# A change to a kernel

A Trainium2 kernel in raw Bass. Each change is traced through the code before it is run; then its result is given, and at the end why.

## The inputs

The reference program's inputs, by name, type and shape:

~~~text
x: float32 [3125, 128]
src: int32 [53125]
dst: int32 [53125]
edge_attr_32: float32 [53125, 32]
L0_gnn_Wq: float32 [128, 128]
L0_gnn_bq: float32 [128]
L0_gnn_Wk: float32 [128, 128]
L0_gnn_bk: float32 [128]
L0_gnn_Wv: float32 [128, 128]
L0_gnn_bv: float32 [128]
L0_gnn_We: float32 [32, 8]
L0_gnn_be: float32 [8]
L0_gnn_Wo: float32 [128, 128]
L0_gnn_bo: float32 [128]
L1_gnn_W: float32 [128, 128]
L1_gnn_b: float32 [128]
~~~

## The kernel

This version passes the check below. Parts that the changes do not touch are left out, as marked.

~~~python
from contextlib import ExitStack
import numpy as np
import concourse.bass as bass
from concourse import mybir
F32 = mybir.dt.float32
BF16 = mybir.dt.bfloat16
F16 = mybir.dt.float16
I32 = mybir.dt.int32
ALU = mybir.AluOpType
ACT = mybir.ActivationFunctionType
AX_X = mybir.AxisListType.X
P = 128
N = 3125
NT = 25
NPAD = NT * P
E = 53125
T = 13
GE = P * T
GROUPS = -(-E // GE)
H = 8
DH = 16
D = 128
EF = 32
C = H * (DH + 1)
HT = H * T
BIG = -1.0e30
EPS_LN = 1e-5
ATANH_MAX = 1.0 - 1e-5
SERIES_BELOW = 0.125
HI, LO = 50, 64
PCH = 5
CH = [(0, 4), (4, 8), (8, 12), (12, 13)]
NCH = len(CH)
TA = CH[2][1]
HALF = 7
TB = CH[2][0]
LASTCUT = 3
TV = T - 2
class Steps:
    def __init__(self, nc, eng, sem, base):
        self.nc, self.eng, self.sem, self.base, self.k = nc, eng, sem, base, 0
    def mark(self, ins):
        self.k += 1
        ins.then_inc(self.sem, 1)
    def sync(self):
        self.eng.wait_ge(self.sem, self.base + self.k)
    def then(self, ins):
        self.mark(ins)
        self.eng.wait_ge(self.sem, self.base + self.k)
    def check(self, total):
        assert self.k == total, (self.k, total)
def wait_apart(eng, sem, value, passed):
    if not isinstance(value, int):
        value = eng.to_reg(value)
    eng.wait_ge(*passed)
    eng.wait_ge(sem, value)
NA = 11
NB = 5
N1 = 17
DG = GROUPS // 2
W = 32
T1 = T + 2
T2 = 2 * T - T1
MORE = T1 - T
# ... lines 65 to 67 left out
EB = 512 // NT
ROWS = ROW0[-1] + W
CB = -(-ROWS // EB)
BANK_ROWS = [(max(ROWS - EB * (CB - k), 0), ROWS - EB * (CB - k - 1)) for k in range(CB)]
COVER = [min(t for t in range(T1) if ROW0[t] <= e0 and ROW0[t] + W >= e1) for e0, e1 in BANK_ROWS]
TOUCH = [[t for t in range(T1) if ROW0[t] < e1 and ROW0[t] + W > e0] for e0, e1 in BANK_ROWS]
COUNT_ORDER = [sorted([(k, t) for k in range(CB) for t in TOUCH[k] if max(t, COVER[k]) == now],
                      key=lambda kt: (kt[0], kt[1] != COVER[kt[0]], kt[1])) for now in range(T1)]
LAST = [[t for now in COUNT_ORDER for k, t in now if k == bank][-1] for bank in range(CB)]
FINISHED = [k for now in COUNT_ORDER for k, t in now if t == LAST[k]]
assert FINISHED == list(range(CB))
FREED = [1 + max(k for k in range(CB) if t in TOUCH[k]) for t in range(T1)]
ROUND = 12582912.0
SC = H + C + 1
TILES = GROUPS * T
DQ = 104
NE = 14
NN = 2
NE1 = 1
NN1 = 13
def rsqrt(link, y, v, t):
    nc_v = link.nc.vector
    then = link.then
    then(nc_v.tensor_scalar(y.bitcast(I32), v.bitcast(I32), 1, None, ALU.logical_shift_right))
    then(nc_v.tensor_scalar(y.bitcast(I32), y.bitcast(I32), -1.0, float(0x5F3759DF), ALU.mult, ALU.add))
    for _ in range(3):
        then(nc_v.tensor_tensor(t, y, y, ALU.mult))
        then(nc_v.scalar_tensor_tensor(out=t, in0=t, scalar=-0.5, in1=v, op0=ALU.mult, op1=ALU.mult))
        then(nc_v.scalar_tensor_tensor(out=y, in0=t, scalar=1.5, in1=y, op0=ALU.add, op1=ALU.mult))
def build(nc, x, src_t, dst_t, dst_before, dst_after, dst_first, dst_run, src_run, attr, wqkv, bqkv, we, be, wo, bo, w1t, b1,
          ident_in, iota_in, imj_in, out):
    q_tab = nc.dram_tensor("q_tab", (NPAD, D), F32, kind="Internal").ap()
    kv_tab = nc.dram_tensor("kv_tab", (NPAD, 2 * D), F32, kind="Internal").ap()
    x2_tab = nc.dram_tensor("x2_tab", (NPAD, D + 1), F32, kind="Internal").ap()
    hs_tab = nc.dram_tensor("hs_tab", (NPAD, D), F32, kind="Internal").ap()
    dinv_tab = nc.dram_tensor("dinv_tab", (NPAD, 1), F32, kind="Internal").ap()
    od_tab = nc.dram_tensor("od_tab", (NPAD, 1), F32, kind="Internal").ap()
    state_tab = nc.dram_tensor("state_tab", (NPAD, SC), F32, kind="Internal").ap()
    sum_tab = nc.dram_tensor("sum_tab", (NPAD, D), F32, kind="Internal").ap()
    line_tab = nc.dram_tensor("line_tab", (2 * GROUPS, P), BF16, kind="Internal").ap()
    late_src = nc.dram_tensor("late_src", (DG, GE), I32, kind="Internal").ap()
    late_dst = nc.dram_tensor("late_dst", (DG, GE), I32, kind="Internal").ap()
    dloc_tab = nc.dram_tensor("dloc_tab", (TILES, P), BF16, kind="Internal").ap()
    with ExitStack() as ctx:
        def sb(name, shape, dt=F32):
            return ctx.enter_context(nc.sbuf_tensor(name, shape, dt))
        def pb(name, shape, dt=F32):
            return ctx.enter_context(nc.psum_tensor(name, shape, dt))
        def sem(name):
            return ctx.enter_context(nc.semaphore(name))
# ... lines 118 to 176 left out
        S = sb("S", [P, 2, T, P])
        ST = sb("ST", [P, 2, T, P])
# ... lines 179 to 194 left out
        R = sb("R", [P, 2, C + 1])
# ... lines 196 to 228 left out
        def place(tile, at, n=DG * T1):
            return tile[:, at * DG * T1:at * DG * T1 + n]
        def runs(words):
            return words.rearrange("p (g t) -> p g t", g=DG)
# ... lines 233 to 246 left out
        def oh_key(t):
            at = t % 8 * NT * W
            return oh_keys[t // 8][:, at:at + NT * W]
# ... lines 250 to 276 left out
        ps_f = pb("ps_f", [P, 512])
# ... lines 278 to 317 left out
        s_od = sem("s_od")
# ... lines 319 to 350 left out
        s_agn = sem("s_agn")
        s_agTp = sem("s_agTp")
# ... lines 353 to 411 left out
        def node_rows(tab):
            return tab.rearrange("(p n) d -> p n d", n=NT)
# ... lines 414 to 417 left out
        def h1_of(i):
            bank = [ps_q[0], ps_q[1], ps_s[0], ps_s[1], ps_b, ps_r, turned[1]][i // 4]
            return bank[:, i % 4 * D:(i % 4 + 1) * D]
        def bank_rows(k):
            w = BANK_ROWS[k][1] - BANK_ROWS[k][0]
            return count_banks[k][:, 0:NT * w].rearrange("p (h e) -> p h e", e=w)
        def known(g):
            return isinstance(g, int)
        def orderly(eng, passed):
            wait_apart(eng, s_orderly, 1, passed)
            return eng.to_reg(eng.value_load(orderly_i[0:1, 0:1], min_val=0, max_val=1))
        @block.sync
        def _(sp):
# ... lines 431 to 467 left out
            def base_of(g):
                return sp.value_load(base_i[0:1, g:g + 1] if known(g) else base_i[0:1, bass.ds(g, 1)],
                                     min_val=0, max_val=N - P)
            def load_dloc(g, b):
                if not (known(g) and g < 2):
                    wait_apart(sp, s_st, g - 1, (s_base, 1))
                sp.dma_start(dloc_b[:, b, :], dloc_tab.rearrange("(g t) p -> g (t p)", t=T)[bass.ds(g, 1), :]
                             .partition_broadcast(P)).then_inc(s_dlocb[b], 16)
            def load_edges(g, b):
                if not (known(g) and g < 2):
                    wait_apart(sp, s_bias, g - 1, (s_base, 1))
                sp.dma_start(attr_s[:, b, 0:3, :],
                             attr[bass.ds(g, 1), 0:3 * P, :].rearrange("o (k p) e -> p (o k) e", p=P)).then_inc(s_attr[b], 16)
                sp.dma_start(attr_s[0:EF, b, 3, :],
                             attr[bass.ds(g, 1), 3 * P:T * EF, :].rearrange("o p e -> p (o e)")).then_inc(s_attr[b], 16)
                w = base_of(g)
                if not (known(g) and g < 2):
                    wait_apart(sp, s_qt, NCH * (g - 1), (s_base, 1))
                sp.dma_start(qwin[:, b, :], q_tab[bass.ds(w, P), :]).then_inc(s_qwin[b], 16)
            def load_nodes(g, b):
                w = base_of(g)
                if not (known(g) and g < 2):
                    wait_apart(sp, s_x2, 2 * g - 2, (s_base, 1))
                sp.dma_start(xwin[:, b, 0:D], x[bass.ds(w, P), :]).then_inc(s_xwin[b], 16)
            def store_nodes(g, b):
                w = base_of(g)
                wait_apart(sp, s_x2, 2 * g + 2, (s_base, 1))
                if not (known(g) and g == 0):
                    wait_apart(sp, s_x2st, 16 * g, (s_base, 1))
                sp.dma_start(x2_tab[bass.ds(w, P), :], x2[:, b, :]).then_inc(s_x2st, 16)
            def load_late():
                sp.wait_ge(s_flat, 32)
                for rest, more, flat in ((src_rest, src_more, late_src), (dst_rest, dst_more, late_dst)):
                    sp.dma_start(rest[:], flat[:, MORE * P:].rearrange("n (p t) -> p n t", t=T2)).then_inc(s_more, 16)
                    with nc.allow_non_contiguous_dma("one edge to a partition"):
                        for k in range(MORE):
                            sp.dma_start(more[:, :, k], flat[:, P * k:P * (k + 1)].rearrange("n p -> p n")).then_inc(s_more, 16)
            for flat, edges in ((late_src, src_i), (late_dst, dst_i)):
                sp.dma_start(flat.rearrange("n (p t) -> p n t", t=T), edges[:, 1::2, :]).then_inc(s_flat, 16)
            in_order = orderly(sp, (s_base, 1))
            with sp.If_eq(in_order, 1):
# ... lines 509 to 523 left out
                load_late()
                def turn(g, b, more=True):
                    if more:
                        load_dloc(g + 1, 1 - b)
                    load_edges(g, b)
                    store_nodes(g - 2, b)
                    load_nodes(g, b)
# ... lines 531 to 575 left out
            def load_window(g, b):
                w = base_of(g)
                if not (known(g) and g < 2):
                    wait_apart(sp, s_y1, g - 1, (s_base, 1))
                sp.dma_start(xwin[:, b, 0:D], x2_tab[bass.ds(w, P), 0:D]).then_inc(s_xw1[b], 16)
                sp.dma_start(xwin[:, b, D:D + 1], dinv_tab[bass.ds(w, P), :]).then_inc(s_xw1[b], 16)
            def store_out(g, b):
                w = base_of(g)
                wait_apart(sp, s_y1, g + 1, (s_base, 1))
                if not (known(g) and g == 0):
                    wait_apart(sp, s_yst, 16 * g, (s_base, 1))
                sp.dma_start(out[bass.ds(w, P), :], y_out[:, b, :]).then_inc(s_yst, 16)
            with sp.If_eq(in_order, 1):
                load_window(0, 0)
                load_window(1, 1)
                with sp.Fori(1, GROUPS // 2) as n:
                    for b in range(2):
                        store_out(2 * n + b - 2, b)
# ... lines 594 to 597 left out
            with sp.Else():
# ... lines 599 to 602 left out
                def node_tile(n, rows=P):
                    sp.dma_start(e_old[:, 0:D], sum_tab[bass.ds(n * P, P), :]).then_inc(s_n_got1, 16)
                    sp.dma_start(xwin[:, 0, 0:D], x2_tab[bass.ds(n * P, P), 0:D]).then_inc(s_n_got1, 16)
                    sp.dma_start(xwin[:, 0, D:D + 1], dinv_tab[bass.ds(n * P, P), :]).then_inc(s_n_got1, 16)
                    wait_apart(sp, s_n_y1, n + 1, (s_base, 1))
                    sp.dma_start(out[bass.ds(n * P, rows), :], y_out[0:rows, 0, :]).then_inc(s_n_put1, 16)
                    wait_apart(sp, s_n_put1, 16 * n + 16, (s_base, 1))
                with sp.Fori(0, NT - 1) as n:
                    node_tile(n)
                node_tile(NT - 1, N - (NT - 1) * P)
        @block.gpsimd
        def _(pool):
            nc.gpsimd.memset(we4[:], 0.0).then_inc(s_pool0, 1)
            pool.wait_ge(s_pool0, 1)
            def tables():
                pool.wait_ge(s_kvt[0], 16 * 4)
                pool.wait_ge(s_kvt[1], 16 * 2)
            def at(j):
                return bass.IndirectOffsetOnAxis(ap=e_idx[:, j:j + 1], axis=0)
            def gather(g, b):
                wait_apart(pool, s_idx, g + 1, (s_pool0, 1))
                for c, (t0, t1) in enumerate(CH):
                    if c in (0, 2) and not (known(g) and g < 2):
                        wait_apart(pool, s_wv, 2 * g - 3 + c // 2, (s_pool0, 1))
                    for t in range(t0, t1):
                        if t == HALF:
                            wait_apart(pool, s_kv[b][c], 32 * (g - b) + 16 * (t - t0), (s_pool0, 1))
                        pool.indirect_dma_start(out=kv[:, b, t, :], out_offset=None, in_=kv_tab,
                                                in_offset=bass.IndirectOffsetOnAxis(ap=idx[:, b, t:t + 1], axis=0))\
                            .then_inc(s_kv[b][c], 16)
            in_order = orderly(pool, (s_pool0, 1))
            with pool.If_eq(in_order, 1):
                tables()
                gather(0, 0)
                gather(1, 1)
                with pool.Fori(1, GROUPS // 2) as n:
                    gather(2 * n, 0)
                    gather(2 * n + 1, 1)
            with pool.Else():
# ... lines 642 to 644 left out
                pool.wait_ge(s_e_init, 16 * (NT + 1))
                with pool.Fori(0, TILES) as k:
                    wait_apart(pool, s_e_idx, 2 * k + 2, (s_pool0, 1))
                    for i, (rows, tab, j) in enumerate(((e_query, q_tab, 0), (e_kv, kv_tab, 1), (e_old, state_tab, 0),
# ... lines 649 to 655 left out
            def gather1(n, j):
                wait_apart(pool, s_idx1, n + 1, (s_pool0, 1))
                if not (known(n) and n < 2):
                    wait_apart(pool, s_agg1, 2 * n - 2, (s_pool0, 1))
                for t in range(T2):
                    if t == HALF2:
                        wait_apart(pool, s_g1[j], 8 * T2 * (n - j) + 16 * t, (s_pool0, 1))
                    pool.indirect_dma_start(out=kv[:, j, t, 0:D], out_offset=None, in_=hs_tab,
                                            in_offset=bass.IndirectOffsetOnAxis(ap=idx[:, j, t:t + 1], axis=0))\
                        .then_inc(s_g1[j], 16)
            with pool.If_eq(in_order, 1):
                gather1(0, 0)
                gather1(1, 1)
                with pool.Fori(1, DG // 2) as m:
                    gather1(2 * m, 0)
                    gather1(2 * m + 1, 1)
            with pool.Else():
                pool.wait_ge(s_e_init1, 16 * NT)
                with pool.Fori(0, TILES) as k:
                    wait_apart(pool, s_e_idx1, 2 * k + 2, (s_pool0, 1))
                    pool.indirect_dma_start(out=e_kv[:, 0:D], out_offset=None, in_=hs_tab, in_offset=at(1)).then_inc(s_e_got1[0], 16)
# ... lines 677 to 682 left out
        def _(dve):
            V = nc.vector
# ... lines 685 to 693 left out
            def set_idx(g, b, ready):
                V.tensor_copy(idx[:, b, :], src_i[:, g, :] if known(g) else
                              src_i[:, bass.ds(g, 1), :].rearrange("p g t -> p (g t)")).then_inc(ready, 1)
            def stats(st, arrived):
                for c in range(NT // PCH):
                    dve.wait_ge(arrived[c], 16)
                    for i in range(PCH * c, PCH * c + PCH):
                        st.mark(V.bn_stats(st6[:, i, :], xt[:, i, 0:D]))
                    if c:
                        for i in range(PCH * (c - 1), PCH * c):
                            st.mark(V.bn_aggr(mv[:, i, :], st6[:, i, :]))
                    st.sync()
                for i in range(NT - PCH, NT):
                    st.mark(V.bn_aggr(mv[:, i, :], st6[:, i, :]))
                st.sync()
# ... lines 709 to 724 left out
            def qkv_tile(i):
                c = i // PCH
                dve.wait_ge(s_qkvp, i + 1)
                if i % PCH == 0 and c >= 2:
                    dve.wait_ge(s_tab[c % 2], 16 * (c // 2))
                    dve.wait_ge(s_kvt[c % 2], 16 * (c // 2))
                V.scalar_tensor_tensor(out=qkv[:, c % 2, i % PCH, :], in0=qkv_banks[i % 4][:, 0:3 * D], scalar=rs_a[:, i:i + 1],
                                       in1=bqkv_s[:], op0=ALU.mult, op1=ALU.add).then_inc(s_qkv, 1)
# ... lines 733 to 824 left out
            def col(tile, g):
                return tile[:, g:g + 1] if known(g) else tile[:, bass.ds(g, 1)]
            def col3(tile, g):
                return (tile[:, g:g + 1, :] if known(g) else tile[:, bass.ds(g, 1), :]).rearrange("p g t -> p (g t)")
            def shift_matrix(g, b, used, ready):
                if not (known(g) and g < 2):
                    dve.wait_ge(used, g - 1)
                V.tensor_scalar(shift[:, b, :], imj[:], col(delta, g), None, ALU.is_equal).then_inc(ready, 1)
            def edge_one_hots(g, b, ready, t0):
                V.tensor_tensor(S[:, b, t0:T, :], col3(dloc, g)[:, t0:T].unsqueeze(2).to_broadcast([P, T - t0, P]),
                                iota[:].unsqueeze(1).to_broadcast([P, T - t0, P]), ALU.is_equal).then_inc(ready, 1)
            def row_one_hots(g, b):
                dve.wait_ge(s_dlocb[b], 16 * ((g - b) // 2 + 1) if known(g) else (g + (2 - b)) * 8)
                if not (known(g) and g < 2):
                    dve.wait_ge(s_qt, NCH * (g - 1))
                V.tensor_scalar(ST[:, b].rearrange("p t e -> p (t e)"), dloc_b[:, b, :], imj[:, 0:1], None, ALU.is_equal)\
                    .then_inc(s_st, 1)
# ... lines 842 to 846 left out
            pre.then(V.tensor_copy(hi_f[:], part_i))
            pre.then(V.tensor_scalar(part_i, src_i[:], LO - 1, None, ALU.bitwise_and))
            pre.then(V.tensor_copy(lo_f[:], part_i))
            pre.mark(V.memset(od_s[:], 0.0))
            def source_one_hots(g, b, parts=(0, 1)):
                if 0 in parts and not (known(g) and g < 2):
                    dve.wait_ge(s_hist, g - 1)
                for i in parts:
                    oh, part, m = ((oh_hi, hi_f, HI), (oh_lo, lo_f, LO))[i]
                    V.tensor_tensor(oh[:, b], col3(part, g).unsqueeze(1).to_broadcast([P, m, T]),
                                    rep_hi[:, 0:m, :], ALU.is_equal).then_inc(s_oh, 1)
            def add_counts(g):
                dve.wait_ge(s_hist, g + 1)
                if not (known(g) and g == 0):
                    dve.wait_ge(s_od, g)
                V.tensor_tensor(od_s[:], od_s[:], ps_f[0:HI, 3 * D:3 * D + LO], ALU.add).then_inc(s_od, 1)
            def flat(tile):
                return tile[:].rearrange("p h t -> p (h t)")
            def reset8(tile, g):
                return (tile[:, g:g + 1] if known(g) else tile[:, bass.ds(g, 1)]).rearrange("p g h t -> p (g h t)")
            def lines(g):
                return (line[:, g:g + 1, :] if known(g) else line[:, bass.ds(g, 1), :]).rearrange("p g t -> p (g t)")
            def mask8(tile, g):
                return col3(tile, g).unsqueeze(1).to_broadcast([P, H, T])
            def scores(g, b, st, more):
                def product(c):
                    t0, t1 = CH[c]
                    w = t1 - t0
                    dve.wait_ge(s_kv[b][c], 16 * w * ((g - b) // 2 + 1) if known(g) else (g + (2 - b)) * (8 * w))
                    dve.wait_ge(s_qt, NCH * g + c + 1)
                    if c >= 2:
                        st.sync()
                    V.tensor_tensor(prod[:, c % 2, 0:w, :], kv[:, b, t0:t1, 0:D],
                                    ps_q[c % 2][:, 0:w * D].rearrange("p (t d) -> p t d", d=D), ALU.mult).then_inc(s_prod, 1)
                def per_head(c):
                    t0, t1 = CH[c]
                    dve.wait_ge(s_prod, NCH * g + c + 1)
                    st.mark(V.tensor_reduce(sc[:, :, t0:t1].rearrange("p h t -> p t h"),
                                            prod[:, c % 2, 0:t1 - t0, :].rearrange("p t (h d) -> p t h d", d=DH),
                                            AX_X, ALU.add))
                product(0)
                if more:
                    row_one_hots(g + 1, 1 - b)
                for c in range(NCH):
                    if c + 1 < NCH:
                        product(c + 1)
                    per_head(c)
                st.sync()
                dve.wait_ge(s_bias, g + 1)
                V.tensor_tensor(sc[:], sc[:], p_bias.rearrange("p (t h) -> p h t", h=H), ALU.add).then_inc(s_sc, 1)
                if more:
                    source_one_hots(g + 1, 1 - b, (0,))
                dve.wait_ge(s_sc, g + 1)
                if known(g) and g == 0:
                    dve.wait_ge(s_reset8, 2 * H)
                    dve.wait_ge(s_line, 16)
                V.tensor_tensor_scan(out=flat(f1), data0=reset8(fwd_reset8, g), data1=flat(sc), initial=BIG,
                                     op0=ALU.add, op1=ALU.max).then_inc(s_v1, 1)
                if more:
                    source_one_hots(g + 1, 1 - b, (1,))
            def scan_partitions(g, b, st):
                dve.wait_ge(s_v1T, g + 1)
                if not (known(g) and g < 2):
                    dve.wait_ge(s_cfT, g - 1)
                st.mark(V.tensor_copy(c1[:, b, 0:1], c1[:, 1 - b, P:P + 1]))
                V.tensor_tensor_scan(out=c1[:, b, 1:P + 1], data0=lines(g), data1=p_v1, initial=c1[:, 1 - b, P:P + 1],
                                     op0=ALU.add, op1=ALU.max).then_inc(s_cf, 1)
            def backward(g, b, st):
                dve.wait_ge(s_cfT, g + 1)
                st.then(V.tensor_tensor(tmp8[:], mask8(fwd_mask, g), p_c1.unsqueeze(2).to_broadcast([P, H, T]), ALU.add))
                st.then(V.tensor_tensor(f2[:], f1[:], tmp8[:], ALU.max))
                V.tensor_tensor_scan(out=flat(bx)[:, ::-1], data0=reset8(bwd_reset8, g), data1=flat(f2)[:, ::-1],
                                     initial=BIG, op0=ALU.add, op1=ALU.max).then_inc(s_v2, 1)
            def first_row(g, st):
                if not (known(g) and g == 0):
                    dve.wait_ge(s_rc, g)
                st.mark(V.tensor_scalar(isf[:], iota[0:H, :], col(ofirst[0:H], g), None, ALU.is_equal))
            def scan_partitions_back(g, b, st):
                dve.wait_ge(s_v2T, g + 1)
                V.tensor_tensor_scan(out=c2[:, 0:P][:, ::-1], data0=lines(g + GROUPS), data1=p_v2[:, ::-1],
                                     initial=BIG, op0=ALU.add, op1=ALU.max).then_inc(s_cb, 1)
                dve.wait_ge(s_cb, g + 1)
                st.then(V.tensor_tensor(dfac[:], c1[:, b, 0:1], c2[:, 0:1], ALU.subtract))
                V.tensor_scalar(dfac[:], dfac[:], 0.0, None, ALU.min).then_inc(s_dfac, 1)
            def shifted(g, b, st):
                dve.wait_ge(s_cbT, g + 1)
                st.then(V.tensor_tensor(tmp8[:], mask8(bwd_mask, g), p_c2.unsqueeze(2).to_broadcast([P, H, T]), ALU.add))
                st.then(V.tensor_tensor(tmp8[:], bx[:], tmp8[:], ALU.max))
                V.tensor_tensor(z[:], sc[:], tmp8[:], ALU.subtract).then_inc(s_z, 1)
            def factor(g):
                dve.wait_ge(s_fac, g + 1)
                V.scalar_tensor_tensor(out=facd[:], in0=ident[0:H, 0:H], scalar=fac[:], in1=ident[0:H, 0:H],
                                       op0=ALU.mult, op1=ALU.subtract).then_inc(s_facd, 1)
            def weigh(g, b):
                dve.wait_ge(s_p, g + 1)
                w4 = wv[:, :, 0:C].rearrange("p t (h e) -> p t h e", e=DH + 1)
                for t0, t1 in ((0, TB), (TB, T)):
                    V.tensor_tensor(w4[:, t0:t1, :, 0:DH], kv[:, b, t0:t1, D:2 * D].rearrange("p t (h d) -> p t h d", d=DH),
                                    w4[:, t0:t1, :, DH:DH + 1].to_broadcast([P, t1 - t0, H, DH]), ALU.mult).then_inc(s_wv, 1)
            def carry(g, b, st):
                dve.wait_ge(s_rc, g + 1)
                st.mark(V.tensor_scalar(fb[:], p_fb, 1.0, None, ALU.add))
                st.mark(V.tensor_copy(R[:, b, C:C + 1], p_rc[:, C:C + 1]))
                st.sync()
                st.mark(V.tensor_tensor(R[:, b, 0:C].rearrange("p (h e) -> p h e", h=H),
                                        p_rc[:, 0:C].rearrange("p (h e) -> p h e", h=H),
                                        fb[:].unsqueeze(2).to_broadcast([P, H, DH + 1]), ALU.mult))
            def add_sums(g, b, st):
                st.sync()
                V.tensor_tensor(R[:, b, :], R[:, b, :], ps_r[:, 0:C + 1], ALU.add).then_inc(s_R, 1)
            def average(g, b, st):
                dve.wait_ge(s_R, g + 1)
                r3 = R[:, b, 0:C].rearrange("p (h e) -> p h e", h=H)
                st.then(V.tensor_scalar(rden[:].unsqueeze(2), r3[:, :, DH:DH + 1], 1e-10, None, ALU.add))
                st.then(V.reciprocal(rden[:], rden[:]))
                V.tensor_tensor(agn[:].rearrange("p (h d) -> p h d", h=H), r3[:, :, 0:DH],
                                rden[:].unsqueeze(2).to_broadcast([P, H, DH]), ALU.mult).then_inc(s_agn, 1)
            def new_rows(g, b):
                dve.wait_ge(s_o, g + 1)
                dve.wait_ge(s_xwin[b], 16 * ((g - b) // 2 + 1) if known(g) else (g + (2 - b)) * 8)
                if not (known(g) and g < 2):
                    dve.wait_ge(s_x2st, 16 * (g - 1))
                V.tensor_tensor(x2[:, b, 0:D], ps_f[:, D:2 * D], xwin[:, b, 0:D], ALU.add).then_inc(s_x2, 1)
                V.tensor_copy(x2[:, b, D:D + 1], R[:, b, C:C + 1]).then_inc(s_x2, 1)
            def square_norm(i):
                dve.wait_ge(s_xn2, i + 1)
                M_.mark(V.scalar_tensor_tensor(out=hsq[:, i % 2, :], in0=xn[:, i % 4, :], scalar=0.0, in1=xn[:, i % 4, :],
                                               op0=ALU.max, op1=ALU.mult, accum_out=ss_t[:, i:i + 1]))
            def step(g, b, edges=True, nodes=True, more=True, far=True):
                A = Steps(nc, dve, s_dA, NA * g)
                B = Steps(nc, dve, s_dB, NB * (g - 1))
                if edges:
                    scores(g, b, A, more)
                if edges:
                    scan_partitions(g, b, A)
                if nodes:
                    carry(g - 1, 1 - b, B)
                if edges:
                    backward(g, b, A)
                if nodes:
                    add_sums(g - 1, 1 - b, B)
                if edges:
                    if far:
                        set_idx(g + 2, b, s_idx)
                    scan_partitions_back(g, b, A)
                    shifted(g, b, A)
                if nodes:
                    average(g - 1, 1 - b, B)
                    B.check(NB)
                if edges:
                    weigh(g, b)
                    first_row(g, A)
                    if more:
                        shift_matrix(g + 1, 1 - b, s_rc, s_S)
                        edge_one_hots(g + 1, 1 - b, s_S, TA)
                if nodes:
                    new_rows(g - 1, 1 - b)
                if edges:
                    add_counts(g)
                    factor(g)
                    A.check(NA)
            source_one_hots(0, 0)
            def tile_ids(k, st, idx_ready, rep_ready):
                V.tensor_copy(e_idx[:, 0:1], dst_i[:].rearrange("p g t -> p (g t)")[:, bass.ds(k, 1)]).then_inc(idx_ready, 1)
                V.tensor_copy(e_idx[:, 1:2], src_i[:].rearrange("p g t -> p (g t)")[:, bass.ds(k, 1)]).then_inc(idx_ready, 1)
                dve.wait_ge(idx_ready, 2 * k + 2)
                st.then(V.tensor_copy(e_ids[:], e_idx[:]))
                V.tensor_scalar(dst_rep, iota[:], 0.0, e_ids[:, 0:1], ALU.mult, ALU.add).then_inc(rep_ready, 1)
                V.tensor_scalar(src_rep, iota[:], 0.0, e_ids[:, 1:2], ALU.mult, ALU.add).then_inc(rep_ready, 1)
            def edge_tile(k):
                st = Steps(nc, dve, s_e_own, NE * k)
                tile_ids(k, st, s_e_idx, s_e_rep)
                dve.wait_ge(s_e_repT, k + 1)
                st.mark(V.tensor_scalar(same_dst, ps_s[0][:, 0:P], e_ids[:, 0:1], None, ALU.is_equal))
                st.then(V.tensor_scalar(same_src, ps_s[0][:, P:2 * P], e_ids[:, 1:2], None, ALU.is_equal))
                st.mark(V.tensor_scalar(far_dst, same_dst, 1.0, -BIG, ALU.subtract, ALU.mult))
                for s_got in s_e_got:
                    dve.wait_ge(s_got, 16 * k + 16)
                st.then(V.tensor_tensor(e_prod, e_query, e_kv[:, 0:D], ALU.mult))
                st.then(V.tensor_reduce(e_sc[:], e_prod.rearrange("p (h d) -> p h d", d=DH), AX_X, ALU.add))
                dve.wait_ge(s_e_bias, k + 1)
                st.then(V.tensor_tensor(e_sc[:], e_sc[:], ps_b[:, 0:H], ALU.add))
                V.tensor_copy(sc_rep, e_sc[:].unsqueeze(2).to_broadcast([P, H, P])).then_inc(s_e_sc, 1)
# ... lines 1030 to 1053 left out
            def node_tile(n):
                st = Steps(nc, dve, s_n_own, NN * n)
                dve.wait_ge(s_n_got, 32 * n + 32)
                old3 = e_old[:, H:H + C].rearrange("p (h e) -> p h e", h=H)
                st.then(V.tensor_scalar(rden[:].unsqueeze(2), old3[:, :, DH:DH + 1], 1e-10, None, ALU.add))
                st.then(V.reciprocal(rden[:], rden[:]))
                V.tensor_tensor(agn[:].rearrange("p (h d) -> p h d", h=H), old3[:, :, 0:DH],
                                rden[:].unsqueeze(2).to_broadcast([P, H, DH]), ALU.mult).then_inc(s_n_agn, 1)
                dve.wait_ge(s_n_o, n + 1)
                V.tensor_tensor(x2[:, 0, 0:D], ps_f[:, D:2 * D], e_kv[:, 0:D], ALU.add).then_inc(s_n_x2, 1)
                V.tensor_copy(x2[:, 0, D:D + 1], e_old[:, H + C:SC]).then_inc(s_n_x2, 1)
                st.check(NN)
            def edge_tile1(k):
                st = Steps(nc, dve, s_e_own1, NE1 * k)
                tile_ids(k, st, s_e_idx1, s_e_rep1)
                dve.wait_ge(s_e_repT1, k + 1)
                V.tensor_scalar(same_dst, ps_s[0][:, 0:P], e_ids[:, 0:1], None, ALU.is_equal).then_inc(s_e_same1, 1)
                for s_got in s_e_got1:
                    dve.wait_ge(s_got, 16 * k + 16)
                dve.wait_ge(s_e_sum1, k + 1)
                V.tensor_tensor(e_new[:, 0:D], e_old[:, 0:D], ps_r[:, 0:D], ALU.add).then_inc(s_e_new1, 1)
                dve.wait_ge(s_e_put1, 16 * k + 16)
# ... lines 1076 to 1078 left out
                dve.wait_ge(s_n_got1, 48 * n + 48)
                V.tensor_scalar(agn[:], e_old[:, 0:D], xwin[:, 0, D:D + 1], None, ALU.mult).then_inc(s_n_z1, 1)
                dve.wait_ge(s_n_ss1, n + 1)
                st.then(V.tensor_scalar(v_, ss[:], 1e-30, None, ALU.max))
                rsqrt(st, y_, v_, t_)
                V.tensor_tensor(nrm[:], ss[:], y_, ALU.mult).then_inc(s_n_norm1, 1)
                dve.wait_ge(s_n_th1, n + 1)
                st.then(V.tensor_scalar(a_, y_, 1e15, th[:], ALU.min, ALU.mult))
                V.scalar_tensor_tensor(out=y_out[:, 0, :], in0=agn[:], scalar=a_, in1=xwin[:, 0, 0:D],
                                       op0=ALU.mult, op1=ALU.add).then_inc(s_n_y1, 1)
                st.check(NN1)
            def late_rows():
                st = Steps(nc, dve, s_rest, 0)
                dve.wait_ge(s_more, 32 + 32 * MORE)
                st.mark(V.tensor_tensor(rest_nloc[:], base_f[:, 1::2].unsqueeze(2).to_broadcast([P, DG, T2]), dst_rest[:],
                                        ALU.subtract))
                st.then(V.tensor_tensor(run_row[:, :, T:], dst_more[:], base_f[:, ::2].unsqueeze(2).to_broadcast([P, DG, MORE]),
                                        ALU.subtract))
                for k in range(T, T1):
                    st.mark(V.tensor_scalar(run_row[:, :, k:k + 1], run_row[:, :, k:k + 1], float(ROW0[k]), None, ALU.subtract))
                st.sync()
            in_order = orderly(dve, (s_tab[0], 16))
            with dve.If_eq(in_order, 1):
                row_one_hots(0, 0)
                step(0, 0, nodes=False)
                step(1, 1)
                late_rows()
                with dve.Fori(1, GROUPS // 2 - 1) as n:
                    step(2 * n, 0)
                    step(2 * n + 1, 1)
                step(GROUPS - 2, 0, far=False)
                step(GROUPS - 1, 1, more=False, far=False)
                step(GROUPS, 0, edges=False)
            with dve.Else():
                late_rows()
                dve.wait_ge(s_reset8, 2 * H)
                dve.wait_ge(s_Sa, NCH - 1)
                V.memset(e_new, 0.0).then_inc(s_e_blank, 1)
                dve.wait_ge(s_e_blank, 1)
                V.memset(e_new[:, 0:H], BIG).then_inc(s_e_blank, 1)
                V.memset(od_t[:], 0.0).then_inc(s_e_blank, 1)
                dve.wait_ge(s_e_init, 16 * (NT + 1))
                with dve.Fori(0, TILES) as k:
                    edge_tile(k)
                with dve.Fori(0, NT) as n:
                    node_tile(n)
            def set_rest(n, j):
                V.tensor_copy(idx[:, j, 0:T2], src_rest[:, n, :] if known(n) else
                              src_rest[:, bass.ds(n, 1), :].rearrange("p g t -> p (g t)")).then_inc(s_idx1, 1)
            M_ = Steps(nc, dve, s_dM, 0)
            for j in range(2):
                set_rest(j, j)
            M_.mark(V.tensor_scalar(src_hi[:, :, 0:T], src_run_i[:], -(NT // 2), 1.0 / NT, ALU.add, ALU.mult))
            M_.then(V.tensor_scalar(src_hi[:, :, T:], src_more[:], -(NT // 2), 1.0 / NT, ALU.add, ALU.mult))
            M_.then(V.tensor_scalar(src_hi, src_hi, ROUND, None, ALU.add))
            M_.then(V.tensor_scalar(src_hi, src_hi, ROUND, None, ALU.subtract))
            M_.mark(V.scalar_tensor_tensor(out=src_key[:, :, 0:T], in0=src_hi[:, :, 0:T], scalar=-float(NT), in1=src_run_i[:],
                                           op0=ALU.mult, op1=ALU.add))
# ... lines 1137 to 1188 left out
            def shift1(g, b):
                if not (known(g) and g < 2):
                    dve.wait_ge(s_agg1, g - 1)
                V.tensor_scalar(shift[:, b, :], imj[:], col(delta, g), None, ALU.is_equal).then_inc(s_shift1, 1)
            def run_one_hots(n, t):
                if not (known(n) and n == 0):
                    dve.wait_ge(s_cnt, CB * (n - 1) + FREED[t])
                V.tensor_scalar(oh_key(t), iota_key, run_col(src_key, n, t), None, ALU.is_equal).then_inc(s_ohr, 1)
                V.tensor_scalar(oh_node[:, t, :], iota_b[:], run_col(src_hi, n, t), None, ALU.is_equal).then_inc(s_ohr, 1)
            def run_col(tile, n, t):
                flat_ = tile.rearrange("p g t -> p (g t)")
                return flat_[:, n * T1 + t:n * T1 + t + 1] if known(n) else flat_[:, bass.ds(n * T1 + t, 1)]
            def window(g, b, st, more):
                dve.wait_ge(s_agg1, g + 1)
                V.tensor_copy(R[:, b, 0:D], sums[b]).then_inc(s_R1, 1)
                dve.wait_ge(s_R1, g + 2)
                dve.wait_ge(s_xw1[b], 16 * (g + 2 - b))
                st.then(V.tensor_scalar(zz[:, b, :], R[:, b, 0:D], xwin[:, b, D:D + 1], None, ALU.mult))
                if more:
                    shift1(g + 2, b)
                st.mark(V.scalar_tensor_tensor(out=hsq[:, b, :], in0=zz[:, b, :], scalar=1.0, in1=zz[:, b, :], op0=ALU.mult,
                                               op1=ALU.mult, accum_out=ss2[:, b:b + 1]))
            def pair(n, j, more=True, far=True):
                st = Steps(nc, dve, s_d1, N1 * n)
                window(2 * n, 0, st, more)
                if far:
                    for t in range(T1):
                        run_one_hots(n + 2, t)
# ... lines 1217 to 1233 left out
            with dve.If_eq(in_order, 1):
# ... lines 1235 to 1240 left out
                pair(1, 1)
                with dve.Fori(1, DG // 2 - 1) as m:
                    pair(2 * m, 0)
                    pair(2 * m + 1, 1)
                pair(DG - 2, 0, far=False)
                pair(DG - 1, 1, more=False, far=False)
            with dve.Else():
                V.memset(e_new, 0.0).then_inc(s_e_blank1, 1)
                dve.wait_ge(s_e_init1, 16 * NT)
                with dve.Fori(0, TILES) as k:
                    edge_tile1(k)
                with dve.Fori(0, NT) as n:
                    node_tile1(n)
        @block.scalar
        def _(act):
            A = nc.scalar
            def centred(i):
                if i % PCH == 0:
                    act.wait_ge(s_mean, i // PCH + 1)
                if i >= 4:
                    act.wait_ge(s_xnT, i - 3)
                A.activation(xn[:, i % 4, :], xt[:, i, 0:D], ACT.Relu, bias=neg_mean[:, i:i + 1]).then_inc(s_xn, 1)
# ... lines 1263 to 1278 left out
            def one_hots(g, b, chunks):
                if 0 in chunks and not (known(g) and g < 2):
                    act.wait_ge(s_agg, g - 1)
                for c in chunks:
                    t0, t1 = CH[c]
                    for t in range(t0, t1):
                        A.activation(S[:, b, t, :], iota[:], ACT.Abs, bias=nloc[:, g, t:t + 1] if known(g) else
                                     nloc[:, bass.ds(g, 1), t:t + 1].rearrange("p g t -> p (g t)")).then_inc(s_Sab, 1)
                    act.wait_ge(s_Sab, TA * g + t1)
                    A.activation(S[:, b, t0:t1, :], S[:, b, t0:t1, :], ACT.Relu, bias=1.0, scale=-1.0).then_inc(s_Sa, 1)
            def agg_copy(g):
                act.wait_ge(s_agTp, g + 1)
                if not (known(g) and g == 0):
                    act.wait_ge(s_o, g)
                A.copy(agT[:], ps_f[:, 0:D]).then_inc(s_agT, 1)
            def carry_factor(g):
                act.wait_ge(s_dfac, g + 1)
                A.activation(fac[:], dfac[:], ACT.Exp).then_inc(s_fac, 1)
            def weights(g):
                act.wait_ge(s_z, g + 1)
                if not (known(g) and g == 0):
                    act.wait_ge(s_agg, g)
                A.activation(wv[:, :, 0:C].rearrange("p t (h e) -> p h t e", e=DH + 1)[:, :, :, DH], z[:], ACT.Exp)\
                    .then_inc(s_p, 1)
            def step(g, b, nodes=True, more=True):
                if more:
                    one_hots(g + 1, 1 - b, (0, 1))
                carry_factor(g)
                weights(g)
                if nodes:
                    agg_copy(g - 1)
                if more:
                    one_hots(g + 1, 1 - b, (2,))
# ... lines 1312 to 1318 left out
            with act.If_eq(in_order, 1):
                step(0, 0, nodes=False)
                with act.Fori(0, GROUPS // 2 - 1) as n:
                    step(2 * n + 1, 1)
                    step(2 * n + 2, 0)
                step(GROUPS - 1, 1, more=False)
                agg_copy(GROUPS - 1)
            with act.Else():
                with act.Fori(0, TILES) as k:
                    wait_apart(act, s_e_z, 2 * k + 2, (s_reset, 2))
                    A.activation(e_exp[:], e_exp[:], ACT.Exp).then_inc(s_e_exp, 1)
                with act.Fori(0, NT) as n:
                    wait_apart(act, s_n_agTp, n + 1, (s_reset, 2))
                    A.copy(agT[:], ps_f[:, 0:D]).then_inc(s_n_agT, 1)
# ... lines 1333 to 1342 left out
            def norm_part(n):
                act.wait_ge(s_norm1, n + 1)
                A.activation(th2[:], nrm2[:], ACT.Tanh).then_inc(s_th1, 1)
            def one_hots1(n, j, chunks=CH2):
                if chunks[0][0] == 0 and not (known(n) and n < 2):
                    act.wait_ge(s_agg1, 2 * n - 2)
                for t0, t1 in chunks:
                    for t in range(t0, t1):
                        A.activation(S[:, j, t, :], iota[:], ACT.Abs, bias=rest_nloc[:, n, t:t + 1] if known(n) else
                                     rest_nloc[:, bass.ds(n, 1), t:t + 1].rearrange("p g t -> p (g t)")).then_inc(s_Sab, 1)
                    act.wait_ge(s_Sab, TA * GROUPS + T2 * n + t1)
                    A.activation(S[:, j, t0:t1, :], S[:, j, t0:t1, :], ACT.Relu, bias=1.0, scale=-1.0).then_inc(s_S1, 1)
            def count_copies(n, banks):
                if 0 in banks and not (known(n) and n == 0):
                    act.wait_ge(s_agg1, 2 * n - 1)
                for k in banks:
                    act.wait_ge(s_cnt, CB * n + k + 1)
                    A.copy(counts[:, :, BANK_ROWS[k][0]:BANK_ROWS[k][1]], bank_rows(k)).then_inc(s_cntc, 1)
            with act.If_eq(in_order, 1):
                one_hots1(0, 0)
                one_hots1(1, 1)
                count_copies(0, range(CB))
                def pair(n, j, more=True, far=True):
                    if more:
                        count_copies(n + 1, range(CB))
                    if far:
                        one_hots1(n + 2, j, CH2[:2])
                    norm_part(n)
                    if far:
                        one_hots1(n + 2, j, CH2[2:])
                pair(0, 0)
                pair(1, 1)
                with act.Fori(1, DG // 2 - 1) as m:
                    pair(2 * m, 0)
                    pair(2 * m + 1, 1)
                pair(DG - 2, 0, far=False)
                pair(DG - 1, 1, more=False, far=False)
            with act.Else():
                with act.Fori(0, NT) as n:
                    wait_apart(act, s_n_z1, n + 1, (s_reset, 2))
                    A.activation(hsq[:, 0, :], agn[:], ACT.Square, accum_out=ss[:]).then_inc(s_n_ss1, 1)
# ... lines 1384 to 1386 left out
        def _(pe):
            M = nc.tensor
            pe.wait_ge(s_id, 16)
            def turn_tile(i):
                pe.wait_ge(s_xn, i + 1)
                if i >= 2:
                    pe.wait_ge(s_hT, i - 1)
                M.transpose(ps_s[i % 2][:, 0:D], xn[:, i % 4, :], ident[:]).then_inc(s_xnT, 1)
            turn_tile(0)
            for i in range(NT):
# ... lines 1397 to 1402 left out
                if i >= 4:
                    pe.wait_ge(s_qkv, i - 3)
                M.matmul(qkv_banks[i % 4][:, 0:3 * D], hT[:, i % 2, :], wqkv_s[:], start=True, stop=True).then_inc(s_qkvp, 1)
                if i == 15:
                    pe.wait_ge(s_in, 16 * 18)
# ... lines 1408 to 1417 left out
            def bias(g, b, parts):
                if 0 in parts:
                    if not (known(g) and g == 0):
                        pe.wait_ge(s_sc, g)
                    M.matmul(p_bias, ones_row[:], be_r[:].rearrange("p t h -> p (t h)"), start=True, stop=False)
                    pe.wait_ge(s_attr[b], 32 * ((g - b) // 2 + 1) if known(g) else (g + (2 - b)) * 16)
                for k in parts:
                    r, w = (P, 4 * H) if k < 3 else (EF, H)
                    mm = M.matmul(p_bias[:, 4 * H * k:4 * H * k + w], attr_s[0:r, b, k, :], we4[0:r, 0:w],
                                  start=False, stop=k == 3)
                if 3 in parts:
                    mm.then_inc(s_bias, 1)
            def query(g, b, chunks):
                if 0 in chunks:
                    pe.wait_ge(s_qwin[b], 16 * ((g - b) // 2 + 1) if known(g) else (g + (2 - b)) * 8)
                for c in chunks:
                    t0, t1 = CH[c]
# ... lines 1435 to 1442 left out
            def turned_front(g):
                pe.wait_ge(s_v1, g + 1)
                M.transpose(p_v1, f1[:, :, T - 1], ident[:]).then_inc(s_v1T, 1)
            def window_sums(g, b, edges=True):
                pe.wait_ge(s_wv, 2 * g + 1)
                pe.wait_ge(s_Sa, (NCH - 1) * (g + 1))
# ... lines 1449 to 1461 left out
                pe.wait_ge(s_facd, g + 1)
                M.matmul(p_fb, isf[:], facd[:], start=True, stop=True).then_inc(s_rc, 1)
            def step(g, b, edges=True, nodes=True, more=True):
                if edges:
                    query(g, b, (2, 3))
                if nodes:
                    window_sums(g - 1, 1 - b, edges)
                elif edges:
                    turned_front(g)
                if edges:
                    wait_apart(pe, s_cf, g + 1, (s_part, 1))
                    M.transpose(p_c1, c1[:, b, 0:P], ident[0:H, 0:H]).then_inc(s_cfT, 1)
                    pe.wait_ge(s_oh, 2 * g + 2)
                    if not (known(g) and g == 0):
                        pe.wait_ge(s_od, g)
                    for t in range(T):
                        mm = M.matmul(ps_f[0:HI, 3 * D:3 * D + LO], oh_hi[:, b, :, t], oh_lo[:, b, :, t],
                                      start=(t == 0), stop=(t == T - 1))
                    mm.then_inc(s_hist, 1)
                    pe.wait_ge(s_v2, g + 1)
                    M.transpose(p_v2, bx[:, :, 0], ident[:]).then_inc(s_v2T, 1)
                    wait_apart(pe, s_cb, g + 1, (s_part, 1))
                    M.transpose(p_c2, c2[:, 1:P + 1], ident[0:H, 0:H]).then_inc(s_cbT, 1)
                if edges and more:
                    query(g + 1, 1 - b, (0,))
                if nodes:
                    pe.wait_ge(s_agn, g)
                    M.transpose(ps_f[:, 0:D], agn[:], ident[:]).then_inc(s_agTp, 1)
                if edges and more:
                    bias(g + 1, 1 - b, (0, 1))
                    query(g + 1, 1 - b, (1,))
                if nodes:
                    pe.wait_ge(s_agT, g)
                    if not (known(g) and g == 1):
                        pe.wait_ge(s_x2, 2 * g - 2)
                    M.matmul(ps_f[:, D:2 * D], ones_row[:], bo_s[:], start=True, stop=False)
                    M.matmul(ps_f[:, D:2 * D], agT[:], wo_s[:], start=False, stop=True).then_inc(s_o, 1)
                if edges and more:
                    bias(g + 1, 1 - b, (2, 3))
# ... lines 1501 to 1515 left out
            with pe.Else():
                past = (s_part, 1)
                with pe.Fori(0, TILES) as k:
# ... lines 1519 to 1522 left out
                    M.matmul(ps_b[:, 0:H], ones_row[:], be_s[:], start=True, stop=False)
                    M.matmul(ps_b[:, 0:H], e_attr, we4[0:EF, 0:H], start=False, stop=True).then_inc(s_e_bias, 1)
                    wait_apart(pe, s_e_sc, k + 1, past)
                    for h in range(H):
# ... lines 1527 to 1529 left out
                    M.matmul(ps_r[:, 0:C + 1], same_dst, e_wv, start=True, stop=True)
                    M.matmul(ps_r[:, C + 1:C + 2], same_src, e_wv[:, C:C + 1], start=True, stop=True).then_inc(s_e_sum, 1)
                with pe.Fori(0, NT) as n:
                    wait_apart(pe, s_n_agn, n + 1, past)
                    M.transpose(ps_f[:, 0:D], agn[:], ident[:]).then_inc(s_n_agTp, 1)
                    wait_apart(pe, s_n_agT, n + 1, past)
                    M.matmul(ps_f[:, D:2 * D], ones_row[:], bo_s[:], start=True, stop=False)
                    M.matmul(ps_f[:, D:2 * D], agT[:], wo_s[:], start=False, stop=True).then_inc(s_n_o, 1)
            def turn_node(i):
                pe.wait_ge(s_xn2, i + 1)
                if i >= 2:
                    pe.wait_ge(s_h2T, i - 1)
                M.transpose(turned[i % 2][:, 0:D], xn[:, i % 4, :], ident[:]).then_inc(s_xn2T, 1)
            turn_node(0)
            for i in range(NT):
                if i + 1 < NT:
                    turn_node(i + 1)
                pe.wait_ge(s_h2T, i + 1)
                M.matmul(h1_of(i), hT[:, i % 2, :], w1_s[:], start=True, stop=True).then_inc(s_h1, 1)
            def count(n):
                if not (known(n) and n == 0):
# ... lines 1551 to 1562 left out
            def carried(g, b):
                pe.wait_ge(s_shift1, g + 1)
                pe.wait_ge(s_R1, g + 1)
                M.matmul(sums[b], shift[:, b, :], R[:, 1 - b, 0:D], start=False, stop=True).then_inc(s_agg1, 1)
            def counted_sums(n):
                if known(n) and n == 0:
                    pe.wait_ge(s_cblank, 1)
                pe.wait_ge(s_cntc, CB * (n + 1))
                for i in range(NT):
                    M.matmul(sums[0], counts[:, i, :], hs_t[:, i, :], start=(i == 0), stop=False)
                carried(2 * n, 0)
            def gathered_sums(n, j, more):
                if more:
                    pe.wait_ge(s_cntc, CB * (n + 1) + 1)
                pe.wait_ge(s_S1, len(CH2) * (n + 1))
                pe.wait_ge(s_g1[j], 8 * T2 * (n + 2 - j))
                for t in range(T2):
                    M.matmul(sums[1], S[:, j, t, :], kv[:, j, t, 0:D], start=(t == 0), stop=False)
                carried(2 * n + 1, 1)
            def pair(n, j, more=True):
                counted_sums(n)
                if more:
                    count(n + 1)
                gathered_sums(n, j, more)
# ... lines 1587 to 1596 left out
            with pe.Else():
                with pe.Fori(0, TILES) as k:
# ... lines 1599 to 1601 left out
                    wait_apart(pe, s_e_got1[0], 16 * k + 16, past)
                    M.matmul(ps_r[:, 0:D], same_dst, e_kv[:, 0:D], start=True, stop=True).then_inc(s_e_sum1, 1)
def kernel(**inputs):
    import concourse.bacc as _bacc
    from concourse.bass_utils import run_bass_kernel_spmd as _run
    a = {k: np.ascontiguousarray(v) for k, v in inputs.items()}
    def filled(v, rows, value=0):
        full = np.full((rows,) + v.shape[1:], value, v.dtype)
        full[:len(v)] = v
        return full
    def lanes(v):
        return v.reshape(GROUPS, P, T).transpose(1, 0, 2)
    def in_runs(v):
        return v.reshape(DG, 2, T, P)[:, 0]
# ... lines 1616 to 1618 left out
    before = np.concatenate([np.full(1, -1, np.int32), runs[:-1, T - 1]]).reshape(GROUPS, P).T
    after = np.concatenate([runs[1:, 0], np.full(1, -1, np.int32)]).reshape(GROUPS, P).T
# ... lines 1621 to 1640 left out
    aps = {k: nc.dram_tensor(f"in_{k}", v.shape, mybir.dt.from_np(v.dtype), kind="ExternalInput").ap()
           for k, v in ins.items()}
    out = nc.dram_tensor("out", (N, D), F32, kind="ExternalOutput").ap()
# ... lines 1644 to 1647 left out
~~~

## The check

Each version is built for the chip and then run in the instruction-level simulator with its race detector on. The run must end, and the outputs must be finite and agree with the reference within bounds. A version can fail by a data race, a semaphore race, a deadlock, NaN or inf, wrong values, a read of memory that it has not written, or a refusal by the build. The simulator fills memory that was never written with NaN and refuses most reads of bytes that still belong to an earlier tile.

## Change 1, to the kernel above

~~~diff
--- before.py
+++ after.py
@@ -30,6 +30,7 @@
 HI, LO = 50, 64
 PCH = 5
 CH = [(0, 4), (4, 8), (8, 12), (12, 13)]
+OLD_ROWS = 2
 NCH = len(CH)
 TA = CH[2][1]
 HALF = 7
@@ -868,7 +869,7 @@
                 return (line[:, g:g + 1, :] if known(g) else line[:, bass.ds(g, 1), :]).rearrange("p g t -> p (g t)")
             def mask8(tile, g):
                 return col3(tile, g).unsqueeze(1).to_broadcast([P, H, T])
-            def scores(g, b, st, more):
+            def scores(g, b, st, more, old):
                 def product(c):
                     t0, t1 = CH[c]
                     w = t1 - t0
@@ -888,6 +889,8 @@
                 if more:
                     row_one_hots(g + 1, 1 - b)
                 for c in range(NCH):
+                    if c == OLD_ROWS:
+                        settle(g, b, old)
                     if c + 1 < NCH:
                         product(c + 1)
                     per_head(c)
@@ -972,11 +975,18 @@
                 dve.wait_ge(s_xn2, i + 1)
                 M_.mark(V.scalar_tensor_tensor(out=hsq[:, i % 2, :], in0=xn[:, i % 4, :], scalar=0.0, in1=xn[:, i % 4, :],
                                                op0=ALU.max, op1=ALU.mult, accum_out=ss_t[:, i:i + 1]))
-            def step(g, b, edges=True, nodes=True, more=True, far=True):
+            def settle(g, b, old):
+                if old:
+                    new_rows(g - 2, b)
+                if not (known(g) and g == 0):
+                    add_counts(g - 1)
+            def step(g, b, edges=True, nodes=True, more=True, far=True, old=True):
                 A = Steps(nc, dve, s_dA, NA * g)
                 B = Steps(nc, dve, s_dB, NB * (g - 1))
                 if edges:
-                    scores(g, b, A, more)
+                    scores(g, b, A, more, old)
+                else:
+                    settle(g, b, old)
                 if edges:
                     scan_partitions(g, b, A)
                 if nodes:
@@ -999,10 +1009,7 @@
                     if more:
                         shift_matrix(g + 1, 1 - b, s_rc, s_S)
                         edge_one_hots(g + 1, 1 - b, s_S, TA)
-                if nodes:
-                    new_rows(g - 1, 1 - b)
                 if edges:
-                    add_counts(g)
                     factor(g)
                     A.check(NA)
             source_one_hots(0, 0)
@@ -1100,15 +1107,18 @@
             in_order = orderly(dve, (s_tab[0], 16))
             with dve.If_eq(in_order, 1):
                 row_one_hots(0, 0)
-                step(0, 0, nodes=False)
-                step(1, 1)
+                step(0, 0, nodes=False, old=False)
+                step(1, 1, old=False)
                 late_rows()
-                with dve.Fori(1, GROUPS // 2 - 1) as n:
+                step(2, 0)
+                step(3, 1)
+                with dve.Fori(2, GROUPS // 2 - 1) as n:
                     step(2 * n, 0)
                     step(2 * n + 1, 1)
                 step(GROUPS - 2, 0, far=False)
                 step(GROUPS - 1, 1, more=False, far=False)
                 step(GROUPS, 0, edges=False)
+                new_rows(GROUPS - 1, 1)
             with dve.Else():
                 late_rows()
                 dve.wait_ge(s_reset8, 2 * H)
~~~

### Trace

1. The hunks in order.
- `OLD_ROWS = 2` is a Python constant.
- `scores` gains `old`, and at `c == OLD_ROWS` calls `settle(g, b, old)` before `product(3)`.
- `settle` issues `new_rows(g - 2, b)` (ps_f columns 128:256, xwin, R, x2, s_o, s_xwin, s_x2st, s_x2) and `add_counts(g - 1)` (od_s, ps_f columns 384:448, s_hist, s_od). Without edges, `step` calls it directly.
- `new_rows(g - 1, 1 - b)` and `add_counts(g)` leave the tail of `step`.
- The driver peels steps 2 and 3, starts Fori at 2 and adds a last `new_rows(GROUPS - 1, 1)`.

2. Coverage. GE is 128*13 = 1664, and 53125/1664 rounds up to GROUPS = 32. Step 0 has `old=False` and skips counts. Step 1 does add_counts(0). Step 2 does new_rows(0,0) and add_counts(1), and step 3 does new_rows(1,1) and add_counts(2). Fori covers n = 2..14, steps 4..29, giving rows 2..27 and counts 3..28. Steps 30 and 31 give rows 28, 29 and counts 29, 30. Step 32 gives rows 30 and count 31, and the tail call gives rows 31. Each index 0..31 occurs once and in order, so s_x2 ends at 64 and s_od at 32.

3. Slots and runtime wait values. For g = 2n, rows 2n-2 use b = 0, and `(g + (2 - b)) * 8` gives 16n; the known form gives 16*((2n-2)/2+1) = 16n. For g = 2n+1, rows 2n-1 use b = 1, and (2n-1+1)*8 = 16n, again equal. Does `dve.wait_ge(s_x2st, 16 * (g - 1))` go negative? At n = 2 it is 16 for row 2 and 32 for row 3. Rows 0 and 1 come from known steps and skip it. The peel is exactly what keeps the value positive.

4. R. Rows g-2 read `R[:, b, C:C + 1]`. In step g-1, `carry(g-2, b)` and `add_sums(g-2, b)` wrote that slot, and `average` waited `s_R, g - 1`. Is it overwritten before the read? In step g, settle comes before `carry(g - 1, 1 - b)`, which writes the other slot. Slot b is written next by carry(g, b) in step g+1. PE waits for s_x2 at 2g-2 in step g before its step g+1 window sums, and carry(g) waits for s_rc g+1 from those sums. The copy is therefore complete before the overwrite. At the end, step 32 writes R[1] for group 31 and the tail call reads R[1].

5. xwin and x2. `load_nodes(g, b)` overwrites xwin[b] after `wait_apart(sp, s_x2, 2 * g - 2, ...)`. Rows 0..g-2 give exactly 2(g-1) increments. x2[b] for rows g-2 needs store g-4 complete; s_x2st at 16*(g-3) covers stores 0..g-4. `store_nodes(g-2)` waits for 2(g-2)+2 = 2g-2, which includes both parts of the row.

6. Can SP deadlock, since s_x2 now arrives a step later? Turn g issues load_dloc(g+1), load_edges(g), store_nodes(g-2), load_nodes(g). The store now blocks until settle in DVE step g. Ahead of settle stand product(0..2), `row_one_hots(g + 1, 1 - b)` and per_head(0), per_head(1). They need dloc g+1 and edges g, both issued in turn g ahead of the store. For g = 5: dloc 6 waits for s_st 5, met by row one-hots 4 in step 3. Edges 5 wait for s_bias 4 and s_qt 16, both from earlier groups. Turn 6 starts after settle(5), and edges 6 are first needed by PE step 5 at query(6). Settle(5) needs nothing of PE step 5 beyond query(5, (2, 3)), its first work. No cycle on SP.

7. Can PE deadlock? PE step g runs query(g,(2,3)), window_sums(g-1), the histogram after `pe.wait_ge(s_od, g)`, and the output projection after s_x2 at 2g-2. Settle(g) supplies s_od = g and s_x2 = 2g-2. It itself waits for s_o g-1 and s_hist g, both from PE step g-1. PE step g-1 needs s_x2 = 2g-4 from settle(g-1), already past. For g = 2: s_x2 2 comes from rows 0, whose s_o 1 comes from PE step 1, where g == 1 skips the s_x2 wait. For g = 32: s_x2 62 comes from settle(32). `source_one_hots(g + 1, ..., (0,))` waits for s_hist g, unchanged and later than settle. ACT's `agg_copy(g-1)` waits for s_agTp g and s_o g-1; it does not wait on settle directly.

8. Is ps_f overwritten, or its bank touched by PE, during the moved reads? The Trainium skill's PSUM page says that two engines in one bank and quadrant collide even at different columns, so the whole bank counts. After s_o g-1, the next printed PE write to ps_f is histogram g, gated by s_od g. add_counts(g-1) raises it after rows g-2, and DVE is FIFO. The ps_f[:, 0:D] transpose waits for s_agn g, from the later `average(g-1)`. The projection waits for s_x2. ACT reads ps_f only after that transpose. Histogram g-1 data stays until add_counts(g-1), because the group g-1 transpose and projection use other columns, and clearing has-written bits does not clear data.

9. Removed position against `factor`: formerly `add_counts(g)` preceded `factor(g)`, so the p_fb matmul (behind s_facd) followed both ps_f reads. Now `s_facd` no longer holds p_fb for group g-1 in PE step g behind settle(g). This matters only if p_fb, or something in the unseen part of window_sums, lives in ps_f. The placement is in left-out lines, so it remains a residual risk. No printed line puts p_fb there, and printed p_rc and p_fb share s_rc and are read together in carry.

10. Counters and prod slots. settle marks nothing on A or B, so `A.check(NA)` and `B.check(NB)` hold. product(3) reuses slot 1 after per_head(1), with `st.sync()` between them, and settle does not touch prod or sc. od_s read-modify-write keeps `dve.wait_ge(s_od, g)`: add_counts(1) waits for 1. s_od and s_x2 keep DVE as their only incrementer in the in-order branch, so no different increment can meet these waits.

11. late_rows after step 1 waits for s_more. load_late waits only for s_flat and stands before `turn` is defined, and store_nodes(0) belongs to turn 2. So rows 0 coming after late_rows closes no loop. Operands are the same as before: a single PSUM input per instruction and fp32 into SBUF. The name `settle` is defined before `step` runs.

12. After the loop, od_s is complete before step 32's carry and rows 31 are complete at the tail call. The readers in unseen lines follow counts that reach the same finals. Weighing it up, every printed wait is met by increments of the right index, and no cycle appears. The riskiest access is the delayed ps_f read, closed in printed code by `pe.wait_ge(s_od, g)` before the histogram. The bank of p_fb is the remaining doubt. The forecast is a pass.

Verdict before the run: it passes the check (chance of passing: 80 in 100).

### Result

The version passed the check. It also gave the right result on a Trainium2 chip.

## Why change 1 passed

A near version failed with a data race:

~~~text
PsumBankConflict: PSUM bank conflict (core 0): PE WRITE(ps_f) and the earlier DVE READ(ps_f) both use PSUM bank 7, partitions 0-31, and nothing orders them: the earlier instruction is DVE instruction #242 and engine PE is only synchronized with DVE instructions through #236.
Prior Instruction I-1811 : DVE TensorTensor wait:S[s_od]>=1 out=[dt.float32@od_s_set:[[64, 50], [1, 64]]] in=[dt.float32@od_s_set:[[64, 50], [1, 64]], dt.float32@ps_f_set+384:[[512, 50], [1, 64]]] op=AluOpType.add  update:S[s_od]++1
[cut]
~~~

From that version to this one:

~~~diff
--- before.py
+++ after.py
@@ -890,6 +890,6 @@
                     row_one_hots(g + 1, 1 - b)
                 for c in range(NCH):
-                    if c == OLD_ROWS and old:
-                        new_rows(g - 2, b)
+                    if c == OLD_ROWS:
+                        settle(g, b, old)
                     if c + 1 < NCH:
                         product(c + 1)
@@ -976,4 +976,9 @@
                 M_.mark(V.scalar_tensor_tensor(out=hsq[:, i % 2, :], in0=xn[:, i % 4, :], scalar=0.0, in1=xn[:, i % 4, :],
                                                op0=ALU.max, op1=ALU.mult, accum_out=ss_t[:, i:i + 1]))
+            def settle(g, b, old):
+                if old:
+                    new_rows(g - 2, b)
+                if not (known(g) and g == 0):
+                    add_counts(g - 1)
             def step(g, b, edges=True, nodes=True, more=True, far=True, old=True):
                 A = Steps(nc, dve, s_dA, NA * g)
@@ -981,6 +986,6 @@
                 if edges:
                     scores(g, b, A, more, old)
-                elif old:
-                    new_rows(g - 2, b)
+                else:
+                    settle(g, b, old)
                 if edges:
                     scan_partitions(g, b, A)
@@ -1006,5 +1011,4 @@
                         edge_one_hots(g + 1, 1 - b, s_S, TA)
                 if edges:
-                    add_counts(g)
                     factor(g)
                     A.check(NA)
~~~

The easiest break is a DVE read of `ps_f` beside a PE write elsewhere in that bank. The Trainium skill's PSUM page makes bank × quadrant the unit, so different columns do not help.

The near version left `add_counts(g)` at the tail of `step` but moved `new_rows` back a group. The message's read, with `S[s_od]>=1` and offset 384, is `add_counts(1)`. Its own `dve.wait_ge(s_hist, g + 1)` orders it only after the histogram. PE next writes `ps_f` by the `agn` transpose and the projection, neither waiting for that add. Counting back from #242 over the add's five predecessors (`edge_one_hots`, `shift_matrix`, `first_row`, two `weigh` products) gives #236, the `agn` product. The PE write is likely that transpose or the projection.

In the base kernel `new_rows(g - 1, 1 - b)` stood before the add, and its `dve.wait_ge(s_o, g + 1)` held the read until the projection was done.

Here `settle` restores the pairing one step later: `new_rows(g - 2, b)` waits for `s_o` at g-1, then `add_counts(g - 1)` reads. The next printed PE write, histogram g, waits on `pe.wait_ge(s_od, g)`. For g = 1 there is no earlier projection, and `s_od` 1 holds back histogram 1 and the transpose behind it.

The trace in hindsight. The forecast was right. Step 8 decided it: it treats the whole bank as the unit, starts from `s_o` g-1 and ends at `pe.wait_ge(s_od, g)`, which is the ordering the near version lacked. It leaves implicit that the add owes its `s_o` protection to `new_rows` standing before it in `settle`.

One clause of step 8 names the wrong group. The transpose and projection that follow histogram g-1 in PE step g-1 are those of group g-2, since `step` handles the nodes of the group before. Those of group g-1 come only after histogram g. The conclusion stands, because both use columns 0:256 and the counts use 384:448. 

Step 9 rested on left-out lines for the place of `p_fb`. The passing run settles that doubt for the race detector, and the separate chip result shows only a right output there. Step 12 also left the later readers of `od_s` to unseen lines; the correct outputs settle that for these runs.

To carry over. When a PSUM read is moved or loses a neighbour on its queue, find which neighbour's wait ordered it against the other engine's writes to any columns of that bank, and check that such a wait still precedes it and that a semaphore after it gates the next write.
